# A change to a kernel

A Trainium2 kernel in raw Bass. Each change is traced through the code before it is run; then its result is given, and at the end why.

## The inputs

The reference program's inputs, by name, type and shape:

~~~text
x: float32 [6250, 256]
src: int32 [200000]
dst: int32 [200000]
edge_weight: float32 [200000]
L0_gnn_weight: float32 [256, 256]
L0_gnn_bias: float32 [256]
L0_mix_Wq: float32 [256, 256]
L0_mix_bq: float32 [256]
L0_mix_Wk: float32 [256, 256]
L0_mix_bk: float32 [256]
L0_mix_Wv: float32 [256, 256]
L0_mix_bv: float32 [256]
L0_mix_Wo: float32 [256, 256]
L0_mix_bo: float32 [256]
L0_mix_W1: float32 [256, 1024]
L0_mix_b1: float32 [1024]
L0_mix_W2: float32 [1024, 256]
L0_mix_b2: float32 [256]
L0_mix_ln1_g: float32 [256]
L0_mix_ln1_b: float32 [256]
L0_mix_ln2_g: float32 [256]
L0_mix_ln2_b: float32 [256]
L0_ffn_gamma: float32 [256]
L0_ffn_beta: float32 [256]
L0_ffn_Wr: float32 [256, 8]
L0_ffn_br: float32 [8]
L0_ffn_W1: float32 [8, 256, 512]
L0_ffn_b1: float32 [8, 512]
L0_ffn_W2: float32 [8, 512, 256]
L0_ffn_b2: float32 [8, 256]
~~~

## The kernel

This version passes the check below. Parts that the changes do not touch are left out, as marked.

~~~python
import concourse.bass as bass
from concourse import mybir
from contextlib import ExitStack
F32 = mybir.dt.float32
BF16 = mybir.dt.bfloat16
F16 = mybir.dt.float16
F32R = mybir.dt.float32r
I32 = mybir.dt.int32
I16 = mybir.dt.int16
U32 = mybir.dt.uint32
ALU = mybir.AluOpType
ACT = mybir.ActivationFunctionType
AX = mybir.AxisListType.X
ds = bass.ds
P = 128
# ... lines 16 to 20 left out
DH = D // NH
# ... lines 22 to 27 left out
NB = -(-N // P)
# ... lines 29 to 35 left out
CH = 8
STREAMS = 2
BATCH = JT * CH
NQ = -(-(EDGE_COLS + 1) // BATCH)
# ... lines 40 to 44 left out
RUN = 16
# ... lines 46 to 50 left out
assert (JT * P + NB * (RUN - 1)) // RUN <= KP
# ... lines 52 to 54 left out
ROOM = STREAMS * (RUN - 1)
HALF = 8
UNITS = HALF // 2
NG = (NE + NB * (ROOM + P - 1)) // P
STEPS_G = -(-NG // HALF)
NG = STEPS_G * HALF
# ... lines 61 to 69 left out
NSLOT = NG * P
assert NG % NPART == 0 and NG // NPART <= 512
ZERO_DMAS = 14
assert NSLOT * RECW % (P * ZERO_DMAS) == 0
ZW0 = NSLOT * RECW // (P * ZERO_DMAS)
DUMP = 2048
assert KP * RUN <= DUMP
# ... lines 77 to 103 left out
def wait(eng, sem, value, passed=None):
# ... lines 105 to 108 left out
class Chain:
    def __init__(self, eng, sem, passed=None):
        self.eng, self.sem, self.base, self.off, self.k, self.passed = eng, sem, 0, 0, 0, passed
    def __call__(self, ins, apart=False):
        self.k += 1
        ins.then_inc(self.sem, 1)
        (wait_apart if apart else wait)(self.eng, self.sem, self.off + (self.base + self.k), self.passed)
# ... lines 116 to 118 left out
    def turn(self, i, per):
        self.base, self.off, self.k = self.base + self.k, i * per, 0
    def end_turn(self, per):
        assert self.k == per, (self.k, per)
    def after(self, turns, per):
        self.base, self.off, self.k = self.base + turns * per, 0, 0
def over_turns(eng, chain, first, last, per, body):
    if chain is not None:
        chain.turn(0, 0)
    with eng.Fori(first, last) as i:
        if chain is not None:
            chain.off, chain.k = i * per - first * per, 0
        body(i)
        if chain is not None:
            chain.end_turn(per)
    if chain is not None:
        chain.after(last - first, per)
def over_sort(eng, chain, per, body):
    half = KEPT // 2
    body(0, GB, GB, 2)
    over_turns(eng, chain, 1, half - 1, per, lambda i: body(i, GB, GB, 2))
    body(half - 1, GB, GB, 1)
    over_turns(eng, chain, half, FULL - 1, per, lambda i: body(i, GB, GB, 0))
# ... lines 142 to 148 stand in the diff
    support = nc.dram_tensor("support", (NB * P, D), F32).ap()
    slots = nc.dram_tensor("slots", (NSLOT + STREAMS * DUMP, RECW), BF16).ap()
    xnb = nc.dram_tensor("xnb", (NB * P, D), F32).ap()
    resid = nc.dram_tensor("resid", (NB * P, D), F32).ap()
    routed = nc.dram_tensor("routed", (E * CAP + PT, ZW), F32).ap()
    ctx = ExitStack()
    with ctx:
        def sem(name):
            return ctx.enter_context(nc.semaphore(name))
        def alloc(stack, name, shape, dt=F32):
            return stack.enter_context(nc.sbuf_tensor(name, shape, dt))
        ident = alloc(ctx, "ident", [P, P])
        iota_row = alloc(ctx, "iota_row", [P, P])
        ones = alloc(ctx, "ones", [P, P])
        eps_col = alloc(ctx, "eps_col", [P, 1])
        b1_cols = alloc(ctx, "b1_cols", [P, E, HC])
        ps = [ctx.enter_context(nc.psum_tensor(f"ps{i}", [P, 512], F32)) for i in range(8)]
        early = ExitStack()
        wg_sb = alloc(early, "wg_sb", [P, KC, D])
# ... lines 168 to 171 left out
        w2_sb = alloc(early, "w2_sb", [P, FC, D])
        bkv_b = alloc(early, "bkv_b", [P, 2 * D])
        row_b = alloc(early, "row_b", [P, 7, D])
        bq_col = alloc(early, "bq_col", [P, KC])
        b1_col = alloc(early, "b1_col", [P, FC])
        blockones = alloc(early, "blockones", [P, P])
        mv = alloc(early, "mv", [P, NB, 2])
        rstd = alloc(early, "rstd", [P, NB])
        kvbd = alloc(early, "kvbd", [P, KC, P])
        ksum = alloc(early, "ksum", [P, KC])
        ksel = alloc(early, "ksel", [P, KC, P])
        stats = alloc(early, "stats", [P, GB, 6])
        gmv = alloc(early, "gmv", [P, GB, 2])
        grs = alloc(early, "grs", [P, GB])
        fmv = alloc(early, "fmv", [P, GB, 2])
        frs = alloc(early, "frs", [P, GB])
        gspan = alloc(early, "gspan", [P, 2, NB])
        gcol = alloc(early, "gcol", [P, 1])
        sorting = ExitStack()
# ... lines 191 to 196 stand in the diff
        before = alloc(sorting, "before", [P, JT, JT, CH], BF16)
        fresh = alloc(sorting, "fresh", [P, CH, NB + 1])
        k16 = alloc(sorting, "k16", [P, 2])
        zeros = alloc(sorting, "zeros", [P, 800], BF16)
        bkt = alloc(sorting, "bkt", [P, ECP], BF16)
        fields = alloc(sorting, "fields", [P, NQ * JT, NF, CH], BF16)
        raw = ExitStack()
        ea = alloc(raw, "ea", [P, ECP])
        eb = alloc(raw, "eb", [P, ECP])
        ec = alloc(raw, "ec", [P, ECP])
        ed = alloc(raw, "ed", [P, ECP])
        raw.close()
        marks = alloc(sorting, "marks", [P, JT, MROWS, CH], F16)
        piece = alloc(sorting, "piece", [P, JT, KP, CH], BF16)
        spread = alloc(sorting, "spread", [P, JT, RUN, NF, CH], BF16)
        onehot = [alloc(sorting, f"onehot{k}", [P, JT, NB, CH], BF16) for k in range(2)]
        place = alloc(sorting, "place", [P, JT, RUN, CH], BF16)
        same = alloc(sorting, "same", [P, JT, JT, CH], BF16)
        rec = [alloc(sorting, f"rec{k}", [P, CH, RUN, RECW], BF16) for k in range(2)]
        st_pos = [alloc(sorting, f"st_pos{k}", [P, CH], I32) for k in range(2)]
        tot = alloc(sorting, "tot", [P, STREAMS, NB])
# ... lines 218 to 224 stand in the diff
        reach = alloc(sorting, "reach", [P, CH, NB + 1])
        top_shift = alloc(sorting, "top_shift", [P, CH])
        rank = alloc(sorting, "rank", [P, NB, CH], F16)
        pos_i = alloc(sorting, "pos_i", [P, BATCH], I32)
        low_i = alloc(sorting, "low_i", [P, BATCH], I32)
        low_b = alloc(sorting, "low_b", [P, BATCH], BF16)
        high_b = alloc(sorting, "high_b", [P, BATCH], BF16)
        xin = alloc(sorting, "xin", [P, GB, D])
        xn1 = alloc(sorting, "xn1", [P, GB, D])
        xnT1 = alloc(sorting, "xnT1", [P, KC, GB * P])
        shift1 = alloc(sorting, "shift1", [P, GB])
        sup_sb = alloc(sorting, "sup_sb", [P, GB, D])
        tally = alloc(sorting, "tally", [P, NQ * CH, NB], F16)
        flags = alloc(sorting, "flags", [P, KEPT, JT * NB * CH], BF16)
        blank = alloc(sorting, "blank", [P, ZW0 // RECW, RECW], BF16)
        sorting.close()
        dest_i = alloc(early, "dest_i", [P, NG], I32)
        raws = [alloc(early, f"raws{a}", [P, WT, RECW], BF16) for a in range(2)]
        t_bits = alloc(early, "t_bits", [P, 3, WT], I32)
        t_dst = [alloc(early, f"t_dst{a}", [P, WT], I32) for a in range(2)]
# ... lines 245 to 269 left out
        R = alloc(early, "R", [P, NB + 1, D])
# ... lines 271 to 277 left out
        tok_all = alloc(late, "tok_all", [P, NB], I32)
# ... lines 279 to 294 left out
        run = alloc(late, "run", [P, GB + 1, E])
# ... lines 296 to 298 left out
        pos_r = [alloc(late, f"pos_r{r}", [P, TOPK, GB], I32) for r in range(ZB)]
        tail_f = alloc(late, "tail_f", [P, E])
        tail_i = alloc(late, "tail_i", [P, E], I32)
        filled_i = alloc(late, "filled_i", [P, E], I32)
# ... lines 303 to 310 left out
        expert_i = alloc(late, "expert_i", [P, NPAIR], I32)
        row_i = alloc(late, "row_i", [P, NPAIR], I32)
# ... lines 313 to 338 left out
        z_ready = sem("z_ready")
        oh_done = sem("oh_done")
        oh_read = sem("oh_read")
        tot_done = sem("tot_done")
        gspan_done = sem("gspan_done")
        gcol_done = sem("gcol_done")
        idx_done = sem("idx_done")
        t1v_done = sem("t1v_done")
        op_done = sem("op_done")
        sorted_ = sem("sorted")
        rec_done = sem("rec_done")
        var_done = sem("var_done")
        std_done = sem("std_done")
        xn_done = sem("xn_done")
        tr_done = sem("tr_done")
        trc_done = sem("trc_done")
        kv_done = sem("kv_done")
        kraw_done = sem("kraw_done")
        v_read = sem("v_read")
# ... lines 358 to 363 stand in the diff
        sup_done = sem("sup_done")
        sup_read = sem("sup_read")
        sup_stored = sem("sup_stored")
        kvacc_done = sem("kvacc_done")
        kvbd_done = sem("kvbd_done")
        iota_done = sem("iota_done")
        flags_done = sem("flags_done")
        flags_summed = sem("flags_summed")
        dest_done = sem("dest_done")
        xa_in = sem("xa_in")
        xf_in = sem("xf_in")
        conv_done = sem("conv_done")
        is_low_done = sem("is_low_done")
        hot_done = sem("hot_done")
        kxn_done = sem("kxn_done")
        ktr_done = sem("ktr_done")
        ktrc_done = sem("ktrc_done")
        scale_done = sem("scale_done")
        summed = sem("summed")
# ... lines 383 to 450 left out
        SCAT_ALL = NQ * CH // STREAMS * 16
# ... lines 452 to 454 left out
        def flagged(q, k, kept):
            if kept:
                return flags[:, ds(q, 1), :].rearrange("p a (j b c) -> p (a j) b c", b=NB, c=CH)
# ... lines 458 to 470 left out
        def _(sp):
            split = P * EDGE_COLS
            sp.wait_ge(e_ready, 1)
            for buf, a in ((eb[:, :].bitcast(I32), src), (ea[:, :].bitcast(I32), dst), (ec[:, :], edge_weight)):
# ... lines 475 to 477 left out
            def load_x(to, g, nb, done):
                if nb == GB:
                    sp.dma_start(to[:, :, :], x[ds(g * (GB * P), GB * P), :].rearrange("(t p) d -> p t d", p=P)).then_inc(done, 16)
# ... lines 481 to 486 left out
            for n, a in enumerate((bo, b2, ln1_g, ln1_b, ln2_g, ln2_b, gnn_b)):
# ... lines 488 to 501 left out
            sp.dma_start(R[:, :, :].rearrange("p a d -> p (a d)").bitcast(BF16).rearrange("p (a w) -> p a w", w=800),
                         zeros[:, None, :].to_broadcast([P, (NB + 1) * D // 400, 800])).then_inc(r_zero, 16)
            for s in range(STREAMS):
                sp.wait_ge(scattered[s], SCAT_ALL)
            sp.wait_ge(sup_stored, STORES)
            table = slots[0:NSLOT, :].rearrange("(g p) c -> p g c", p=P)
# ... lines 508 to 524 left out
            def load_expert(e):
                for n, (w, chunks) in enumerate(((eW1, KC), (eW2, HC))):
                    sp.dma_start(w_all[:, e, n, :].rearrange("p (c n) -> p c n", c=chunks),
                                 w[e, :, :].rearrange("(c p) n -> p c n", p=P)).then_inc(weights_in, 16)
            def first_tail_loads():
# ... lines 530 to 536 left out
                for k, a in enumerate((gamma, beta)):
# ... lines 538 to 599 left out
            def load_pair(i):
# ... lines 601 to 610 left out
                sp.dma_start(zt[i % RING][:, :, :], routed[ds(row, PT), :].rearrange("(t p) c -> p t c", p=P)).then_inc(zt_in[i % RING], 16)
            for i in range(AHEAD):
                load_pair(i)
            for i in range(NPAIR):
                k, j = i // STEP, i % STEP
                if i + AHEAD < NPAIR:
                    load_pair(i + AHEAD)
                if i == 1:
                    store_v(LEAD)
                    load_xb(LEAD + 2)
                    load_y(LEAD + 2)
                if k + LEAD < FULL and j == 2:
                    store_v(k + LEAD + 1)
                    load_xb(k + LEAD + 3)
                    load_y(k + LEAD + 3)
            sp.wait_ge(y_added, 32 * NPAIR)
        @block.gpsimd
        def _(pool):
            seq = Chain(pool, pool_seq)
# ... lines 630 to 635 stand in the diff
                      [[1, ZW0 // RECW]], base=0, channel_multiplier=0).then_inc(z_ready, 1)
# ... lines 637 to 642 stand in the diff
            pool.iota(k16[:, 0:1], [[0, 1]], base=0, channel_multiplier=1, allow_small_or_imprecise_dtypes=True)
            pool.iota(iota_b[:, :, :], [[1, NB], [0, CH]], base=0, channel_multiplier=0,
                      allow_small_or_imprecise_dtypes=True).then_inc(consts, 1)
            pool.affine_select(out=ident[:, :], in_=ones[:, :], compare_op=ALU.is_equal, fill=0.0, base=0,
                               pattern=[[-1, P]], channel_multiplier=1)
            pool.iota(iota_k[:, :, :], [[RUN, KP], [0, CH]], base=0, channel_multiplier=0, allow_small_or_imprecise_dtypes=True)
            pool.iota(iota_r[:, :, :], [[1, RUN], [0, CH]], base=0, channel_multiplier=0, allow_small_or_imprecise_dtypes=True)
            pool.memset(before[:, :, :, :], 0.0)
            seq(pool.memset(fresh[:, :, :], 1.0))
            for j in range(1, JT):
                pool.memset(before[:, j, 0:j, :], 1.0)
# ... lines 654 to 661 stand in the diff
            pool.affine_select(out=bv3, in_=bv3, compare_op=ALU.is_ge, fill=0.0, base=DH - 1,
                               pattern=[[DH, P // DH], [0, DH]], channel_multiplier=-1).then_inc(consts, 1)
            pool.wait_ge(slots_zero, 16 * ZERO_DMAS)
            def scatter(q, k):
                wait_apart(pool, idx_done, q + 1, pool_passed)
                for c in range(CH):
                    s = c % STREAMS
                    if c % (CH // 2) == 0:
                        wait_apart(pool, rec_done, q * 2 + (c // (CH // 2) + 1), pool_passed)
                    if c >= STREAMS or not (isinstance(q, int) and q == 0):
                        wait_apart(pool, scattered[s], q * (16 * CH // STREAMS) + 16 * (c // STREAMS), pool_passed)
                    pool.indirect_dma_start(
                        out=slots, out_offset=bass.IndirectOffsetOnAxis(ap=st_pos[k][0:KP, c:c + 1], axis=0),
                        in_=rec[k][0:KP, c, :, :].rearrange("p r f -> p (r f)"), in_offset=None).then_inc(scattered[s], 16)
            def pair(i, nb, nxt, kept):
                for k in range(2):
                    scatter(i * 2 + k, k)
            over_sort(pool, None, 0, pair)
            for s in range(STREAMS):
# ... lines 681 to 683 left out
            pool.iota(iota_x[:, :, :], [[1, P], [0, HALF]], base=0, channel_multiplier=0, allow_small_or_imprecise_dtypes=True)
            pool.iota(iota_g, [[1, NG]], base=0, channel_multiplier=0, allow_small_or_imprecise_dtypes=True).then_inc(iota_done, 1)
# ... lines 686 to 698 left out
            pool.affine_select(out=tri_l[:, :], in_=ones[:, :], compare_op=ALU.is_gt, fill=0.0, base=0,
                               pattern=[[1, P]], channel_multiplier=-1)
            for t in range(2):
                pool.iota(empty[:, t, TOK:TOK + 1].bitcast(I32), [[0, 1]], base=NB * P + t, channel_multiplier=2)
            pool.iota(tok_all[:, :], [[P, NB]], base=0, channel_multiplier=1)
            pool.iota(part_col[:, :], [[0, 1]], base=0, channel_multiplier=2, allow_small_or_imprecise_dtypes=True)
            seq(pool.iota(first_row[:, :], [[CAP, E]], base=0, channel_multiplier=0, allow_small_or_imprecise_dtypes=True))
            pool.sem_inc(const_l, 1)
            pool.dma_start(routed[E * CAP:E * CAP + PT, :].rearrange("(t p) c -> p t c", p=P), empty[:, :, :]).then_inc(empty_in, 16)
            def send(g, first, last):
                pool.wait_ge(place_done, g + 1)
                for n in range(first, min(last, TOPK * blocks(g))):
# ... lines 711 to 714 left out
            def send_tails(first, last):
                pool.wait_ge(tail_done, 1)
                for e in range(first, last):
# ... lines 718 to 720 left out
            def add_pair(i):
# ... lines 722 to 729 left out
                for t in range(2):
                    pool.indirect_dma_start(
                        out=out, out_offset=bass.IndirectOffsetOnAxis(ap=zt[i % RING][:, t, TOK:TOK + 1].bitcast(I32), axis=0),
# ... lines 733 to 752 left out
        def _(pe):
# ... lines 754 to 756 left out
            pe.matmul(counts, lhsT=zeros[:, 0:P], rhs=zeros[:, 0:NB * CH], start=True, stop=False)
            def flat(q, k, j, kept):
                return flagged(q, k, kept)[:, j, :, :].rearrange("p b c -> p (b c)")
            def sum_tally(q):
                pe.wait_ge(tallied, q + 1)
                pe.matmul(counts, lhsT=ident_h[:, :], rhs=tally[:, ds(q * CH, CH), :].rearrange("p c b -> p (c b)"),
                          start=False, stop=False, skip_group_check=True)
            def add_counts(i, kept):
                for k in range(2):
                    pe.wait_ge(oh_done, i * 2 + (k + 1))
                    for j in range(JT):
                        last = pe.matmul(ps[k][:, 0:NB * CH], lhsT=ones_bf[:, :], rhs=flat(i * 2 + k, k, j, kept),
                                         start=(j == 0), stop=(j == JT - 1))
                    last.then_inc(oh_read, 1)
                    if k == 1 or not (isinstance(i, int) and i == 0):
                        sum_tally(i * 2 + (k - 1))
            add_counts(0, True)
            over_turns(pe, None, 1, KEPT // 2, 0, lambda i: add_counts(i, True))
            over_turns(pe, None, KEPT // 2, PAIRS, 0, lambda i: add_counts(i, False))
            sum_tally(NQ - 1)
            pe.matmul(counts, lhsT=zeros[:, 0:P], rhs=zeros[:, 0:NB * CH], start=False, stop=True).then_inc(tot_done, 1)
            pe.wait_ge(consts, 2)
            pe.wait_ge(gspan_done, 1)
            pe.matmul(ps[6][0:NB, 0:1], lhsT=gspan[:, 0, :], rhs=ident[:, 0:1], start=True, stop=True).then_inc(gcol_done, 1)
            def transposes(nb, source, banks, done):
                for c in range(KC):
# ... lines 783 to 793 stand in the diff
            def sort(q, k, halves=(0, 1)):
                if 0 in halves:
                    pe.wait_ge(op_done, q + 1)
                for c in range(halves[0] * (CH // 2), halves[-1] * (CH // 2) + CH // 2):
                    half, o = c // (CH // 2), c % (CH // 2) * (RUN * NF)
                    if o == 0 and not (isinstance(q, int) and q == 0):
                        pe.wait_ge(rec_done, q * 2 + (half - 1))
                    for j in range(JT):
                        last = pe.matmul(ps[2 + half][0:KP, o:o + RUN * NF], lhsT=piece[:, j, :, c], rhs=spread[:, j, :, :, c],
                                         start=(j == 0), stop=(j == JT - 1))
                    if c % (CH // 2) == CH // 2 - 1:
                        last.then_inc(sorted_, 1)
            def products(i, j):
                if j == 0:
                    pe.wait_ge(trc_done, i + 1)
                if j >= 2 or not (isinstance(i, int) and i == 0):
                    pe.wait_ge(sup_read, i * GB + (j - 1))
                for c in range(KC):
                    last = pe.matmul(ps[5 + j % 2][:, 0:D], lhsT=xnT1[:, c, j * P:(j + 1) * P], rhs=wg_sb[:, c, :],
                                     start=(c == 0), stop=(c == KC - 1))
                last.then_inc(sup_done, 1)
            def turn(i, nb):
                pe.wait_ge(xn_done, i + 1)
                if not (isinstance(i, int) and i == 0):
# ... lines 818 to 871 left out
            def accumulate(b):
                n = P if b < NB - 1 else LASTN
                pe.wait_ge(kphi_done, b + 1)
                for c in range(KC):
                    last = pe.matmul(ps[7][:, c * (P + 4):c * (P + 4) + P + 1], lhsT=kphi[0:n, b % 2, c * P:(c + 1) * P],
                                     rhs=vaug[0:n, b % 2, c, 0:P + 1], start=False, stop=False, skip_group_check=True)
# ... lines 878 to 1019 left out
            def down(i, e):
# ... lines 1021 to 1023 left out
                for t in range(2):
                    for f in range(HC):
                        last = pe.matmul(ps[3][:, t * D:(t + 1) * D], lhsT=h_t[q][:, f, t * P:(t + 1) * P],
                                         rhs=w_all[:, ds(e, 1), 1, f * D:(f + 1) * D].rearrange("p e n -> p (e n)"),
# ... lines 1028 to 1047 left out
        def _(act):
            act.wait_ge(z_ready, 2)
            for k in range(ZERO_DMAS):
                act.dma_start(slots[0:NSLOT, :].rearrange("(p a t) c -> a p (t c)", p=P, a=ZERO_DMAS)[k, :, :],
# ... lines 1052 to 1056 left out
            for q in range(NQ):
                act.wait_ge(oh_read, q + 1)
                act.activation(tally[:, q * CH:(q + 1) * CH, :], ps[q % 2][:, 0:NB * CH].rearrange("p (b c) -> p c b", c=CH),
# ... lines 1060 to 1069 left out
            def pack(q, k):
                for half in range(2):
                    act.wait_ge(sorted_, q * 2 + (half + 1))
                    if half == 0 and not (isinstance(q, int) and q < 2):
                        for s in range(STREAMS):
                            act.wait_ge(scattered[s], q * (16 * CH // STREAMS) - 16 * CH // STREAMS)
                    act.activation(rec[k][0:KP, half * (CH // 2):(half + 1) * (CH // 2), :, :],
                                   ps[2 + half][0:KP, 0:CH // 2 * RUN * NF].rearrange("p (c r f) -> p c r f", r=RUN, f=NF),
                                   ACT.Copy).then_inc(rec_done, 1)
            def count(q):
                if not (isinstance(q, int) and q == 0):
                    act.wait_ge(t1v_done, q)
                act.activation(nrun[:, :, 1:NB + 1], tally[:, ds(q * CH, CH), :], ACT.Copy,
                               bias=(RUN - 1) / (2.0 * RUN), scale=1.0 / RUN).then_inc(parted, 1)
                act.wait_ge(parted, q + 1)
                act.activation(nrun[:, :, 1:NB + 1], nrun[:, :, 1:NB + 1], ACT.Copy, bias=WHOLE).then_inc(counted, 1)
            def take(i, j, nb):
                act.wait_ge(sup_done, i * GB + (j + 1))
                if j == 0 and not (isinstance(i, int) and i == 0):
                    act.wait_ge(sup_stored, i * 16)
                act.activation(sup_sb[:, j, :], ps[5 + j % 2][:, 0:D], ACT.Copy).then_inc(sup_read, 1)
                if j == nb - 1:
                    act.wait_ge(sup_read, i * GB + nb)
                    act.dma_start(support[ds(i * (GB * P), nb * P), :].rearrange("(t p) d -> p t d", p=P),
# ... lines 1094 to 1097 left out
            def normalise(i, nb):
                act.wait_ge(scale_done, i + 1)
                if not (isinstance(i, int) and i == 0):
# ... lines 1101 to 1104 left out
            def pair(i, nb, nxt, kept):
                if not (isinstance(i, int) and i == 0):
# ... lines 1107 to 1219 left out
            def take_up(i):
# ... lines 1221 to 1226 left out
                act.activation(w1_sel[q][:, :], w_all[:, ds(e, 1), 0, :].rearrange("p e n -> p (e n)"), ACT.Copy).then_inc(w1_done, 1)
# ... lines 1228 to 1247 left out
        def _(dve):
            seq = Chain(dve, dve_seq, dve_passed)
            srci, dsti, shifted = [e[:, :].bitcast(I32) for e in (eb, ea, ed)]
# ... lines 1251 to 1255 left out
            weight = ec[:, :].bitcast(I32)
            seq(dve.tensor_scalar(out=shifted, in0=srci, scalar1=7, scalar2=None, op0=ALU.logical_shift_right))
            seq(dve.tensor_copy(out=bkt[:, :], in_=shifted))
            dve.tensor_scalar(out=srci, in0=srci, scalar1=P - 1, scalar2=None, op0=ALU.bitwise_and)
            dve.tensor_scalar(out=dsti, in0=dsti, scalar1=16, scalar2=MARK, op0=ALU.logical_shift_left, op1=ALU.bitwise_or)
            seq(dve.tensor_scalar(out=shifted, in0=weight, scalar1=6, scalar2=0x180, op0=ALU.logical_shift_right, op1=ALU.bitwise_and))
            seq(dve.tensor_tensor(out=dsti, in0=dsti, in1=srci, op=ALU.bitwise_or))
            dve.tensor_scalar(out=srci, in0=weight, scalar1=20, scalar2=0xE00, op0=ALU.logical_shift_right, op1=ALU.bitwise_and)
            seq(dve.tensor_tensor(out=dsti, in0=dsti, in1=shifted, op=ALU.bitwise_or))
            seq(dve.tensor_tensor(out=dsti, in0=dsti, in1=srci, op=ALU.bitwise_or))
            seq(dve.tensor_scalar(out=weight, in0=weight, scalar1=LOW_BITS, scalar2=MARK, op0=ALU.bitwise_and, op1=ALU.bitwise_or))
# ... lines 1267 to 1271 left out
            def flag(q, k, n, kept=False):
                if not kept:
                    dve.wait_ge(oh_read, n - 1)
                dve.tensor_tensor(out=flagged(q, k, kept),
                                  in0=bkt[:, ds(q * BATCH, BATCH)].rearrange("p (j c) -> p j c", c=CH)[:, :, None, :].to_broadcast([P, JT, NB, CH]),
                                  in1=iota_b[:, None, :, :].to_broadcast([P, JT, NB, CH]), op=ALU.is_equal).then_inc(oh_done, 1)
            over_turns(dve, None, 0, KEPT // 2, 0, lambda i: [flag(i * 2 + k, k, i * 2 + k, True) for k in range(2)])
            over_turns(dve, None, KEPT // 2, PAIRS, 0, lambda i: [flag(i * 2 + k, k, i * 2 + k) for k in range(2)])
            dve.wait_ge(tot_done, 1)
            seq(dve.tensor_reduce(out=tot[:, :, :], in_=ps[7][:, 0:NB * CH].rearrange("p (i s b) -> p s b i", i=CH // STREAMS, s=STREAMS),
                                  axis=AX, op=ALU.add))
            seq(dve.tensor_tensor(out=gcount[:, :], in0=tot[:, 0, :], in1=tot[:, 1, :], op=ALU.add))
            seq(dve.tensor_scalar(out=gint[:, :], in0=gcount[:, :], scalar1=float(ROOM + P - 1), scalar2=None, op0=ALU.add))
            seq(dve.tensor_scalar(out=gint[:, :], in0=gint[:, :], scalar1=P.bit_length() - 1, scalar2=None, op0=ALU.logical_shift_right))
            seq(dve.tensor_copy(out=gcount[:, :], in_=gint[:, :]))
            seq(dve.tensor_tensor_scan(out=gspan[:, 0, :], data0=ones[:, 0:NB], data1=gcount[:, :], initial=0.0,
                                       op0=ALU.mult, op1=ALU.add))
            dve.tensor_tensor(out=gspan[:, 1, :], in0=gspan[:, 0, :], in1=gcount[:, :], op=ALU.subtract).then_inc(gspan_done, 1)
            dve.wait_ge(gspan_done, 1)
            dve.wait_ge(consts, 2)
# ... lines 1292 to 1314 stand in the diff
            def name_places(q, k):
                if not (isinstance(q, int) and q < 2):
                    for s in range(STREAMS):
                        dve.wait_ge(scattered[s], q * (16 * CH // STREAMS) - 16 * CH // STREAMS)
                dve.tensor_scalar(out=st_pos[k][:, :], in0=top_shift[:, :], scalar1=k16[:, 1:2], scalar2=None,
                                  op0=ALU.add).then_inc(idx_done, 1)
            def position(q, k, kept):
                b3 = bkt[:, ds(q * BATCH, BATCH)].rearrange("p (j c) -> p j c", c=CH)
                dve.tensor_tensor(out=same[:, :, :, :], in0=b3[:, :, None, :].to_broadcast([P, JT, JT, CH]),
                                  in1=b3[:, None, :, :].to_broadcast([P, JT, JT, CH]), op=ALU.is_equal)
                dve.wait_ge(oh_read, q + (NQ + 1))
                dve.scalar_tensor_tensor(out=rank[:, :, :], in0=first[:, :, 0:NB].rearrange("p c b -> p b c"), scalar=float(RUN),
                                         in1=ps[1][:, 0:NB * CH].rearrange("p (b c) -> p b c", c=CH),
                                         op0=ALU.mult, op1=ALU.add).then_inc(t1v_done, 1)
                dve.wait_ge(t1v_done, q + 1)
                seq(dve.tensor_tensor(out=marks[:, :, 0:NB, :], in0=flagged(q, k, kept),
                                      in1=rank[:, None, :, :].to_broadcast([P, JT, NB, CH]), op=ALU.mult))
                seq(dve.tensor_tensor(out=marks[:, :, NB:MROWS, :], in0=same[:, :, :, :], in1=before[:, :, :, :], op=ALU.mult))
                for w in (28, 14, 7):
                    seq(dve.tensor_tensor(out=marks[:, :, 0:w, :], in0=marks[:, :, 0:w, :], in1=marks[:, :, w:2 * w, :], op=ALU.add))
# ... lines 1335 to 1337 left out
                seq(dve.tensor_scalar(out=low_i[:, :], in0=pos_i[:, :], scalar1=RUN - 1, scalar2=None, op0=ALU.bitwise_and))
                dve.tensor_tensor(out=high_b[:, :], in0=pos_i[:, :], in1=low_i[:, :], op=ALU.subtract)
                seq(dve.tensor_copy(out=low_b[:, :], in_=low_i[:, :]))
            def spread_out(q, k):
                if not (isinstance(q, int) and q == 0):
                    dve.wait_ge(sorted_, q * 2)
                low3, high3 = [a[:, :].rearrange("p (j c) -> p j c", c=CH)[:, :, None, :] for a in (low_b, high_b)]
                seq(dve.tensor_tensor(out=place[:, :, :, :], in0=low3.to_broadcast([P, JT, RUN, CH]),
                                      in1=iota_r[:, None, :, :].to_broadcast([P, JT, RUN, CH]), op=ALU.is_equal))
                dve.tensor_tensor(out=piece[:, :, :, :], in0=high3.to_broadcast([P, JT, KP, CH]),
                                  in1=iota_k[:, None, :, :].to_broadcast([P, JT, KP, CH]), op=ALU.is_equal)
                dve.tensor_tensor(out=spread[:, :, :, :, :].rearrange("p j r f c -> p (j r) f c"),
                                  in0=place[:, :, :, :].rearrange("p j r c -> p (j r) c")[:, :, None, :].to_broadcast([P, JT * RUN, NF, CH]),
                                  in1=fields[:, ds(q * JT, JT), :, :].rearrange("p j f c -> p j (f c)")[:, :, None, :].to_broadcast([P, JT, RUN, NF * CH]),
                                  op=ALU.mult).then_inc(op_done, 1)
# ... lines 1353 to 1359 left out
            def normalise(i, nb):
                dve.wait_ge(std_done, i + 1)
                seq(dve.reciprocal(out=frs[:, 0:nb], in_=frs[:, 0:nb]))
                dve.tensor_copy(out=mv[:, ds(i * GB, nb), :], in_=fmv[:, 0:nb, :])
                dve.tensor_copy(out=rstd[:, ds(i * GB, nb)], in_=frs[:, 0:nb])
                dve.scalar_tensor_tensor(out=shift1[:, 0:nb], in0=fmv[:, 0:nb, 0], scalar=-1.0, in1=frs[:, 0:nb],
                                         op0=ALU.mult, op1=ALU.mult).then_inc(scale_done, 1)
# ... lines 1367 to 1390 left out
            over_sort(dve, seq, SORT_SEQ, pair)
            def close_keys():
                dve.wait_ge(kvacc_done, 1)
                for c in range(KC):
                    o = c * (P + 4)
                    seq(dve.tensor_copy(out=ksum[:, c:c + 1], in_=ps[7][:, o + P:o + P + 1]))
                    seq(dve.scalar_tensor_tensor(out=kvbd[:, c, :], in0=bkv_b[:, D + c * P:D + (c + 1) * P], scalar=ksum[:, c:c + 1],
                                                 in1=ps[7][:, o:o + P], op0=ALU.mult, op1=ALU.add))
                    dve.tensor_tensor(out=kvbd[:, c, :], in0=kvbd[:, c, :], in1=blockones[:, :], op=ALU.mult)
                for c in range(KC):
                    last = dve.tensor_scalar(out=ksel[:, c, :], in0=blockones[:, :], scalar1=ksum[:, c:c + 1], scalar2=None, op0=ALU.mult)
# ... lines 1402 to 1404 left out
            def convert(w, lo=0, hi=WT):
                a, n = w % 2, min(hi, NG - w * WT)
                words = raws[a][:, :, :].rearrange("p t c -> p (t c)").bitcast(I32).rearrange("p (t c) -> p t c", c=2)
                w_word, word = words[:, lo:n, 0], words[:, lo:n, 1]
                bits = [t_bits[:, k, lo:n] for k in range(3)]
                weight = t_w[a][:, lo:n].bitcast(I32)
# ... lines 1411 to 1416 left out
                dve.tensor_scalar(out=t_dst[a][:, lo:n], in0=word, scalar1=16, scalar2=0x1FFF, op0=ALU.logical_shift_right,
                                  op1=ALU.bitwise_and).then_inc(dst_done, 1)
                dve.tensor_scalar(out=bits[0], in0=word, scalar1=P - 1, scalar2=None, op0=ALU.bitwise_and)
                dve.tensor_scalar(out=bits[1], in0=word, scalar1=6, scalar2=0x6000, op0=ALU.logical_shift_left, op1=ALU.bitwise_and)
                dve.tensor_scalar(out=bits[2], in0=word, scalar1=9, scalar2=29, op0=ALU.logical_shift_right, op1=ALU.logical_shift_left)
                seq(dve.tensor_scalar(out=weight, in0=w_word, scalar1=LOW_BITS, scalar2=None, op0=ALU.bitwise_and))
# ... lines 1423 to 1426 left out
            def select(s):
# ... lines 1428 to 1431 left out
                dve.tensor_tensor(out=is_low[h][:, :, :], in0=iota_x[:, :, :],
                                  in1=t_low[a][:, None, col:col + HALF].to_broadcast([P, P, HALF]), op=ALU.is_equal).then_inc(is_low_done, 1)
            def carry_on(s):
                _, where = nc.values_load_multi_w_load_instructions(dest_i[0:1, s * HALF:(s + 1) * HALF], [mybir.EngineType.DVE], min_val=0, max_val=NB)
                for q in range(UNITS):
                    for t in range(2):
                        g = s * HALF + q * 2 + t
                        there = R[:, ds(where[q * 2 + t], 1), :].rearrange("p a d -> p (a d)")
# ... lines 1440 to 1444 left out
            def widen_keys(g):
# ... lines 1446 to 1448 left out
                for j in range(blocks(g)):
                    b = g * GB + j
                    last = dve.tensor_scalar(out=xn[:, j, :], in0=xa[:, j, :], scalar1=mv[:, b, 0:1], scalar2=rstd[:, b:b + 1],
                                             op0=ALU.subtract, op1=ALU.mult)
# ... lines 1453 to 1462 left out
            def widen(n, nb):
# ... lines 1464 to 1466 left out
                for j in range(nb):
                    b = n * GB + j
                    last = dve.tensor_scalar(out=xn[:, j, :], in0=xa[:, j, :], scalar1=mv[:, b, 0:1], scalar2=rstd[:, b:b + 1],
                                             op0=ALU.subtract, op1=ALU.mult)
# ... lines 1471 to 1488 left out
            def weigh_heads(n, nb, step):
# ... lines 1490 to 1496 left out
                else:
                    seq(dve.reciprocal(out=attnT[:, 1, 0:T], in_=attnT[:, 1, 0:T]))
                    for hh in range(KC):
                        last = dve.tensor_tensor(out=attnT[:, hh, 0:T], in0=ps[6 + hh][:, 0:T], in1=attnT[:, hh, 0:T], op=ALU.mult)
                    last.then_inc(attn_done, 1)
            def add_halves(nb, to, base, banks):
                for q in range(-(-nb // 2)):
                    w = min(2, nb - 2 * q)
                    last = dve.tensor_tensor(out=to[:, 2 * q:2 * q + w, :], in0=base[:, 2 * q:2 * q + w, :],
                                             in1=ps[banks + q][:, 0:w * D].rearrange("p (t d) -> p t d", d=D), op=ALU.add)
                return last
            def layer_norm(n, nb, t, m, r, std_ready, rows_gb, to):
                dve.wait_ge(std_ready, n + 1)
                seq(dve.reciprocal(out=r[:, 0:nb], in_=r[:, 0:nb]))
                for j in range(nb):
                    last = dve.scalar_tensor_tensor(out=t[:, j, :], in0=t[:, j, :], scalar=m[:, j, 0:1], in1=row_b[:, rows_gb[0], :],
                                                    op0=ALU.subtract, op1=ALU.mult)
                seq(last)
                for j in range(nb):
                    last = dve.scalar_tensor_tensor(out=to[:, j, :], in0=t[:, j, :], scalar=r[:, j:j + 1], in1=row_b[:, rows_gb[1], :],
                                                    op0=ALU.mult, op1=ALU.add)
# ... lines 1518 to 1522 left out
            for s in range(STREAMS):
# ... lines 1524 to 1584 left out
            def read(g):
# ... lines 1586 to 1588 left out
                base = xb[g % 2]
                seq(dve.tensor_tensor(out=base[:, 0:nb, :], in0=R[:, g * GB:g * GB + nb, :], in1=base[:, 0:nb, :], op=ALU.add))
                dve.scalar_tensor_tensor(out=y[k][:, 0:nb, :], in0=base[:, 0:nb, :], scalar=0.0, in1=y[k][:, 0:nb, :],
                                         op0=ALU.max, op1=ALU.add).then_inc(v_done, 1)
            def spread_of(g):
# ... lines 1594 to 1601 left out
                dve.tensor_scalar(out=lrs[:, g % 2, 0:nb], in0=lmv[:, g % 2, 0:nb, 1], scalar1=1.0 + EPS, scalar2=EPS * EPS,
                                  op0=ALU.mult, op1=ALU.add).then_inc(var_t, 1)
            def norm(g):
# ... lines 1605 to 1610 left out
                for j in range(nb):
                    last = dve.scalar_tensor_tensor(out=z[:, j, 0:D], in0=y[g % 3][:, j, :], scalar=lmv[:, k, j, 0:1],
                                                    in1=lrow_b[:, 0, :], op0=ALU.subtract, op1=ALU.mult)
                seq(last)
                for j in range(nb):
                    last = dve.scalar_tensor_tensor(out=z[:, j, 0:D], in0=z[:, j, 0:D], scalar=lrs[:, k, j:j + 1],
                                                    in1=lrow_b[:, 1, :], op0=ALU.mult, op1=ALU.add)
# ... lines 1618 to 1630 left out
            def mark(n):
                nb = blocks(n)
                seq(dve.tensor_copy(out=topf[:, 0:nb, :], in_=topi[:, 0:nb, 0:TOPK]))
                for m in range(TOPK):
                    last = dve.tensor_tensor(out=chosen[:, m, 0:nb, :], in0=iota_row[:, None, 0:E].to_broadcast([P, nb, E]),
                                             in1=topf[:, 0:nb, m:m + 1].to_broadcast([P, nb, E]), op=ALU.is_equal)
# ... lines 1637 to 1639 left out
            def weigh_shares(n):
# ... lines 1641 to 1644 left out
                seq(dve.tensor_tensor(out=gw[:, 0:nb, 3], in0=gw[:, 0:nb, 1], in1=gw[:, 0:nb, 2], op=ALU.mult))
                for m in range(TOPK):
                    last = dve.tensor_tensor(out=share[:, m, 0:nb, :], in0=chosen[:, m, 0:nb, :],
                                             in1=gw[:, 0:nb, 2 + m:3 + m].to_broadcast([P, nb, E]), op=ALU.mult)
                seq(last)
                dve.tensor_tensor(out=z[:, 0:nb, D:D + E], in0=share[:, 0, 0:nb, :], in1=share[:, 1, 0:nb, :], op=ALU.add)
                dve.tensor_copy(out=z[:, 0:nb, TOK].bitcast(I32), in_=tok_all[:, n * GB:n * GB + nb])
            def settle(n):
# ... lines 1653 to 1659 left out
                for m in range(TOPK):
                    last = dve.tensor_tensor(out=pick[:, m, 0:nb, :], in0=chosen[:, m, 0:nb, :], in1=rowpos[:, 0:nb, :], op=ALU.mult)
# ... lines 1662 to 1664 left out
            def list_pairs(first, last):
                n, partial = last - first, last == NPAIR
                seq(dve.tensor_tensor(out=filled_i[:, :], in0=run[:, 0, :], in1=first_row[:, :], op=ALU.subtract))
                if partial:
                    seq(dve.tensor_scalar(out=filled_i[:, :], in0=filled_i[:, :], scalar1=float(PT - 1), scalar2=None, op0=ALU.add))
                seq(dve.tensor_scalar(out=filled_i[:, :], in0=filled_i[:, :], scalar1=PT.bit_length() - 1, scalar2=None,
                                      op0=ALU.logical_shift_right))
                seq(dve.tensor_tensor_scan(out=ends[:, :], data0=ones[:, 0:E], data1=filled_i[:, :], initial=0.0, op0=ALU.mult, op1=ALU.add))
                seq(dve.tensor_tensor(out=ends[:, :], in0=ends[:, :], in1=taken[:, :], op=ALU.subtract))
                dve.scalar_tensor_tensor(out=taken[:, :], in0=ends[:, :], scalar=float(STEP), in1=taken[:, :], op0=ALU.min, op1=ALU.add)
                seq(dve.tensor_tensor(out=start[:, :], in0=filled_i[:, :], in1=ends[:, :], op=ALU.subtract))
                seq(dve.scalar_tensor_tensor(out=start[:, :], in0=start[:, :], scalar=float(PT), in1=first_row[:, :], op0=ALU.mult, op1=ALU.add))
# ... lines 1677 to 1680 left out
                seq(dve.tensor_tensor(out=past[:, 0:n, :], in0=past[:, 0:n, :], in1=leap[:, None, :].to_broadcast([P, n, E]), op=ALU.mult))
# ... lines 1682 to 1684 left out
                dve.tensor_scalar(out=row_i[:, first:last], in0=hops[:, 0:n], scalar1=float(E * CAP), scalar2=None, op0=ALU.min)
                dve.tensor_scalar(out=expert_i[:, first:last], in0=count_e[:, 0:n], scalar1=float(E - 1), scalar2=None,
# ... lines 1687 to 1693 left out
            dve.tensor_scalar(out=step_row[:, :], in0=iota_row[:, 0:NPAIR - LAST], scalar1=float(PT), scalar2=None, op0=ALU.mult)
            dve.memset(taken[:, :], 0.0)
            dve.memset(leap[:, E - 1:E], float(E * CAP))
# ... lines 1697 to 1725 left out
            def choose(i):
# ... lines 1727 to 1732 left out
                dve.tensor_copy(out=b1_sel[q][:, :], in_=b1_cols[:, ds(e, 1), :].rearrange("p e f -> p (e f)")).then_inc(picked, 1)
                return e
            def weigh(i, e):
# ... lines 1736 to 1739 left out
                seq(dve.tensor_tensor(out=y_w[q][:, :, :], in0=ps[3][:, :].rearrange("p (t d) -> p t d", d=D),
                                      in1=b2_b[:, ds(e, 1), :].to_broadcast([P, 2, D]), op=ALU.add))
                for t in range(2):
                    last = dve.tensor_scalar(out=y_w[q][:, t, :], in0=y_w[q][:, t, :], scalar1=zt[i % RING][:, t, D:D + E][:, ds(e, 1)],
                                             scalar2=None, op0=ALU.mult)
# ... lines 1745 to 1793 left out
~~~

## The check

Each version is built for the chip and then run in the instruction-level simulator with its race detector on. The run must end, and the outputs must be finite and agree with the reference within bounds. A version can fail by a data race, a semaphore race, a deadlock, NaN or inf, wrong values, a read of memory that it has not written, or a refusal by the build. The simulator fills memory that was never written with NaN and refuses most reads of bytes that still belong to an earlier tile. The race detector takes semaphore waits and drains, with what follows from them, as order. Queue order serves between TensorE's matmuls and transposes, except in the row-tile case below; on another engine it does not order a compute instruction's write after an earlier compute instruction's read, whatever the distance. It also counts as data races, when nothing orders them, two engines on one PSUM bank and 32-partition quadrant, reads included; two matmuls from different row tiles of one tiling mode into one bank and quadrant; and two Pool instructions in which different Q7 cores both read or both write the same 16 partitions, the cores being counted from each operand's start partition. A wait on an engine's compute instruction covers its earlier compute instructions. Most reads of SBUF or PSUM bytes last written under another tensor's name are refused, padding included.

## Change 1, to the kernel above

~~~diff
--- before.py
+++ after.py
@@ -142,7 +142,8 @@
     body(FULL - 1, GB, 1, 0)
     body(FULL, 1, 0, 0)
     body(FULL + 1, 0, 0, 0)
-SORT_SEQ = 34
+SORT_SEQ = 28
+DIGIT = 2048
 WHOLE = float(1 << 23)
 def program(nc, x, src, dst, edge_weight, gnn_w, gnn_b, Wq, bq, Wk, bk, Wv, bv, Wo, bo,
             W1, b1, W2, b2, ln1_g, ln1_b, ln2_g, ln2_b, gamma, beta, Wr, br, eW1, eb1, eW2, eb2, out):
@@ -191,6 +192,7 @@
         tri_bf = alloc(sorting, "tri_bf", [P, P], BF16)
         ones_bf = alloc(sorting, "ones_bf", [P, P], BF16)
         ident_h = alloc(sorting, "ident_h", [P, P], F16)
+        digit_h = alloc(sorting, "digit_h", [P, P], F16)
         iota_b = alloc(sorting, "iota_b", [P, NB, CH], BF16)
         iota_k = alloc(sorting, "iota_k", [P, KP, CH], BF16)
         iota_r = alloc(sorting, "iota_r", [P, RUN, CH], BF16)
@@ -218,7 +220,9 @@
         gcount = alloc(sorting, "gcount", [P, NB])
         gint = alloc(sorting, "gint", [P, NB], I32)
         gbase = alloc(sorting, "gbase", [P, NB])
-        runs = alloc(sorting, "runs", [P, CH + STREAMS, NB + 1])
+        runs = alloc(sorting, "runs", [P, STREAMS, NB + 1])
+        runs_i = alloc(sorting, "runs_i", [P, 3, STREAMS, NB + 1], I32)
+        runs_h = alloc(sorting, "runs_h", [P, 2, STREAMS, NB + 1], F16)
         nrun = alloc(sorting, "nrun", [P, CH, NB + 1], F32)
         first = alloc(sorting, "first", [P, CH, NB + 1])
         shift = alloc(sorting, "shift", [P, CH, NB + 1])
@@ -358,6 +362,8 @@
         parted = sem("parted")
         counted = sem("counted")
         tallied = sem("tallied")
+        starts_done = sem("starts_done")
+        runs_done = sem("runs_done")
         kexp_done = sem("kexp_done")
         kphi_done = sem("kphi_done")
         acc_done = sem("acc_done")
@@ -630,6 +636,7 @@
             pool.memset(zeros[:, :], 0.0).then_inc(z_ready, 1)
             pool.memset(ones_bf[:, :], 1.0)
             seq(pool.memset(ident_h[:, :], 1.0))
+            seq(pool.memset(digit_h[:, :], float(DIGIT)))
             seq(pool.memset(ones[:, :], 1.0))
             seq(pool.memset(blank[:, :, :], 0.0))
             pool.iota(blank[:, :, :].rearrange("p t c -> p (t c)").bitcast(I16).rearrange("p (t c) -> p t c", c=RECW)[:, :, RECW - 1],
@@ -637,6 +644,8 @@
             pool.affine_select(out=tri_bf[:, :], in_=ones_bf[:, :], compare_op=ALU.is_gt, fill=0.0, base=0,
                                pattern=[[1, P]], channel_multiplier=-1)
             seq(pool.affine_select(out=ident_h[:, :], in_=ident_h[:, :], compare_op=ALU.is_equal, fill=0.0, base=0,
+                                   pattern=[[-1, P]], channel_multiplier=1))
+            seq(pool.affine_select(out=digit_h[:, :], in_=digit_h[:, :], compare_op=ALU.is_equal, fill=0.0, base=0,
                                    pattern=[[-1, P]], channel_multiplier=1))
             pool.iota(iota_row[:, :], [[1, P]], base=0, channel_multiplier=0, allow_small_or_imprecise_dtypes=True)
             pool.iota(k16[:, 1:2], [[0, 1]], base=0, channel_multiplier=RUN, allow_small_or_imprecise_dtypes=True)
@@ -654,8 +663,7 @@
             pool.memset(fresh[:, :, 0:1], 0.0)
             pool.memset(nrun[:, :, 0:1], 0.0)
             for s in range(STREAMS):
-                for c in range(s, CH + STREAMS, STREAMS):
-                    pool.memset(runs[:, c, NB:NB + 1], float(NSLOT + s * DUMP))
+                pool.memset(runs[:, s, NB:NB + 1], float(NSLOT + s * DUMP))
             bv3 = blockones[:, :].rearrange("p (h d) -> p h d", d=DH)
             seq(pool.affine_select(out=bv3, in_=ones[:, :].rearrange("p (h d) -> p h d", d=DH), compare_op=ALU.is_ge,
                                    fill=0.0, base=0, pattern=[[-DH, P // DH], [0, DH]], channel_multiplier=1))
@@ -783,11 +791,30 @@
                     for j in range(nb):
                         last = pe.transpose(ps[banks[c]][:, j * P:(j + 1) * P], source[:, j, c * P:(c + 1) * P], ident[:, :])
                 last.then_inc(done, 1)
+            begins = ps[0][:, 0:CH * (NB + 1)].rearrange("p (c b) -> p c b", b=NB + 1)
+            def first_runs():
+                pe.wait_ge(starts_done, 1)
+                for c in range(0, CH, STREAMS):
+                    for d, place_value in enumerate((ident_h, digit_h)):
+                        pe.matmul(begins[:, c:c + STREAMS, :], lhsT=place_value[:, :], rhs=runs_h[:, d, :, :],
+                                  start=(d == 0), stop=False, skip_group_check=True)
+                for c in range(STREAMS, CH, STREAMS):
+                    last = pe.matmul(begins[:, c:CH, 0:NB], lhsT=ident_h[:, :], rhs=tally[:, 0:CH - c, :],
+                                     start=False, stop=False, skip_group_check=True)
+                last.then_inc(runs_done, 1)
+            def next_runs(q):
+                for c in range(0, CH, STREAMS):
+                    last = pe.matmul(begins[:, :, 0:NB], lhsT=ident_h[:, :], rhs=tally[:, ds(q * CH - (CH - c), CH), :],
+                                     start=False, stop=False, skip_group_check=True)
+                last.then_inc(runs_done, 1)
             def ranks(q, k, kept):
+                if isinstance(q, int) and q == 0:
+                    first_runs()
+                else:
+                    pe.wait_ge(t1v_done, q)
+                    next_runs(q)
                 if not kept:
                     pe.wait_ge(oh_done, q + (NQ + 1 - KEPT))
-                if not (isinstance(q, int) and q == 0):
-                    pe.wait_ge(t1v_done, q)
                 for j in range(JT):
                     last = pe.matmul(ps[1][:, 0:NB * CH], lhsT=tri_bf[:, :], rhs=flat(q, k, j, kept), start=(j == 0), stop=(j == JT - 1))
                 last.then_inc(oh_read, 1)
@@ -1292,23 +1319,25 @@
             seq(dve.tensor_scalar(out=runs[:, 0, 0:NB], in0=gspan[:, 1, :], scalar1=float(P), scalar2=None, op0=ALU.mult))
             seq(dve.scalar_tensor_tensor(out=runs[:, 1, 0:NB], in0=tot[:, 0, :], scalar=float(RUN - 1), in1=runs[:, 0, 0:NB],
                                          op0=ALU.add, op1=ALU.add))
+            seq(dve.tensor_copy(out=runs_i[:, 0, :, :], in_=runs[:, :, :]))
+            dve.tensor_scalar(out=runs_i[:, 1, :, :], in0=runs_i[:, 0, :, :], scalar1=DIGIT - 1, scalar2=None, op0=ALU.bitwise_and)
+            seq(dve.tensor_scalar(out=runs_i[:, 2, :, :], in0=runs_i[:, 0, :, :], scalar1=DIGIT.bit_length() - 1, scalar2=None,
+                                  op0=ALU.logical_shift_right))
+            dve.tensor_copy(out=runs_h[:, :, :, :], in_=runs_i[:, 1:3, :, :]).then_inc(starts_done, 1)
             dve.wait_ge(gcol_done, 1)
             dve.tensor_copy(out=gcol[0:NB, 0:1], in_=ps[6][0:NB, 0:1])
             def bcast3(a, shape):
                 return a.to_broadcast(shape)
             def locate(q):
-                cnt = tally[:, ds(q * CH, CH), :]
                 dve.wait_ge(counted, q + 1)
-                dve.tensor_tensor_scan(out=first[:, :, :].rearrange("p c b -> p (c b)"),
-                                       data0=fresh[:, :, :].rearrange("p c b -> p (c b)"),
-                                       data1=nrun[:, :, :].bitcast(I16).rearrange("p c (b h) -> p (c b) h", h=2)[:, :, 0],
-                                       initial=0.0, op0=ALU.mult, op1=ALU.add)
-                for c in range(0, CH, STREAMS):
-                    seq(dve.tensor_tensor(out=runs[:, c + STREAMS:c + 2 * STREAMS, 0:NB], in0=runs[:, c:c + STREAMS, 0:NB],
-                                          in1=cnt[:, c:c + STREAMS, :], op=ALU.add))
-                seq(dve.scalar_tensor_tensor(out=shift[:, :, :], in0=first[:, :, :], scalar=-float(RUN), in1=runs[:, 0:CH, :],
+                seq(dve.tensor_tensor_scan(out=first[:, :, :].rearrange("p c b -> p (c b)"),
+                                           data0=fresh[:, :, :].rearrange("p c b -> p (c b)"),
+                                           data1=nrun[:, :, :].bitcast(I16).rearrange("p c (b h) -> p (c b) h", h=2)[:, :, 0],
+                                           initial=0.0, op0=ALU.mult, op1=ALU.add))
+                dve.wait_ge(runs_done, q + 1)
+                seq(dve.scalar_tensor_tensor(out=shift[:, :, :], in0=first[:, :, :], scalar=-float(RUN),
+                                             in1=ps[0][:, 0:CH * (NB + 1)].rearrange("p (c b) -> p c b", b=NB + 1),
                                              op0=ALU.mult, op1=ALU.add))
-                dve.tensor_copy(out=runs[:, 0:STREAMS, 0:NB], in_=runs[:, CH:CH + STREAMS, 0:NB])
                 seq(dve.scalar_tensor_tensor(out=reach[:, :, :], in0=first[:, :, :], scalar=k16[:, 0:1], in1=shift[:, :, :],
                                              op0=ALU.is_le, op1=ALU.mult))
                 seq.later(dve.tensor_reduce(out=top_shift[:, :], in_=reach[:, :, :], axis=AX, op=ALU.max))
~~~

### Trace

1. Hunks in order.
 - `SORT_SEQ` goes 34 to 28; `DIGIT = 2048` is added.
 - SBUF: `digit_h` [P,P] F16, `runs` shrunk to [P, STREAMS, NB+1], `runs_i` and `runs_h` added.
 - Semaphores `starts_done` and `runs_done` are added.
 - Pool: memset and affine_select of `digit_h`; the `runs` dump column is set for two streams only.
 - PE: `begins` is a view of ps[0], CH*(NB+1) columns; `first_runs` and `next_runs` are added; `ranks` calls them, and its `t1v_done` wait moves earlier.
 - DVE: `runs` is split into two digits; `locate` drops its four adds and the copy, and reads ps[0].

2. Chain count. The old `locate` had four `seq` adds (c = 0, 2, 4, 6) that are gone, and the scan gains one `seq`. That is a net -3 per locate and -6 per pair of two batches: 34 - 6 = 28. `end_turn` agrees with `SORT_SEQ = 28`.

3. Do the new operands have writers? `digit_h` is filled with 2048.0 (exact in fp16), then masked to the diagonal, each under `seq`. Both come before the Pool's second `consts` increment. DVE waits `consts` 2 before the `runs` block and PE waits for `starts_done`, so the order carries through. The memset of `runs[:, s, NB:NB + 1]` also precedes that increment. `runs_i[:, 1]` has no `seq`, but the wait on the next instruction's increment covers it before `runs_h` is cast. These reads are ordered and initialised.

4. Digits. The low digit is at most 2047 and the high digit is the value shifted right by 11; both are small integers exact in fp16. Low times 1 plus high times 2048 accumulates in fp32, so precision is no fault.

5. Does ps[0] still have a reader when `first_runs` writes? ScalarE reads ps[q % 2] for the tally. The last `sum_tally(NQ - 1)` waits for `tallied`, then `tot_done`, then DVE, then `starts_done`. Those reads are finished. Whether the omitted PE lines of the pair use ps[0] cannot be told from the printed lines.

6. Does `next_runs(q)` overwrite ps[0] while DVE reads it? PE waits `t1v_done` q. The `rank` instruction that raises it is issued in position(q-1), after locate(q-1), and so follows that locate's ps[0] read on DVE. A wait on an engine's compute instruction covers its earlier compute instructions, so the pair is ordered. In the other direction, `dve.wait_ge(runs_done, q + 1)` matches one increment per batch.

7. Cycle of waits? Locate(q) needs ranks(q) on PE, which needs only `t1v_done` q from the previous position before its runs matmuls. The `oh_done` wait comes after them. The printed part shows no cycle.

8. Arithmetic of `next_runs`, at q = 1. The slices begin at chunks 0, 2, 4, 6 and each covers eight. Column c' gains tallies of chunks c', c'+2, c'+4, c'+6, which is the same-stream work from chunk c' up to chunk 8+c'-2. That is the intended sum. The last q reaches chunk q*8+5, inside the tally.

9. Written-bits in `first_runs`. The loop runs c = 0, 2, 4, 6, and each trip issues d = 0 with `start=(d == 0)` into `begins[:, c:c + STREAMS, :]`. All four regions lie in one 2 KiB bank, over all 128 partitions. The Trainium skill's PSUM page states that a first matmul clears the bits of the whole bank across the quadrants it writes, not only its own columns, and leaves the data.
 - c = 0: clears all, sets columns 0-1; d = 1 adds. Data is right.
 - c = 2: clears all, columns 0-1 included; sets 2-3.
 - c = 4: clears all, sets 4-5.
 - c = 6: clears all, sets 6-7.
 The end state has starts stored in all eight chunk columns, but bits set only for chunks 6 and 7.

10. Do the following adds survive that? The first is c = 2: `pe.matmul(begins[:, c:CH, 0:NB], ... rhs=tally[:, 0:CH - c, :], start=False ...)`. Chunks 2-5 have clear bits in columns 0:NB, so the write overwrites: chunk 2 becomes tally[0] instead of start + tally[0]. Chunks 6 and 7 add correctly. The matmul at c = 4 then accumulates on the lost bases of chunks 4 and 5. `skip_group_check=True` does not alter the bits.

11. Later batches. Chunks 0-1 are still right for q = 0, since nothing else touches them. `next_runs(1)` with c = 0 writes all eight with `start=False`; chunks 0-1 have clear bits and their starts are replaced by tallies. From q = 1, chunks 0-5 lack the bucket start for good. Column NB is outside `0:NB`, so its data keeps the dump address.

12. Consequence. `shift` for a bucket is begin - 16*first. Without the start it is small or negative, so the max in `top_shift` is near 0 for valid runs. `st_pos` = that + 16k, which stays inside `slots`: no out-of-bounds access. Most chunks scatter into the low slots and overwrite each other, while the true bucket regions stay mostly blank. Blank slots were filled with finite values and the records are finite, so nothing here makes NaN. Edges are lost or summed in the wrong place.

13. Could it be reported as a race first? Chunks 2 and 3 go through different `scattered[s]` streams with no mutual wait and may now hit the same DRAM rows. That depends on whether the detector resolves indirect addresses, which the printed lines do not show.

14. Weighing. The lost bases in step 10 are certain on every schedule and give finite but wrong aggregation. The stream overlap in step 13 is a possible earlier report. The other new accesses close. The forecast is wrong values.

Verdict before the run: it gives wrong values (chance of passing: 5 in 100).

### Result

The version failed with a data race.

~~~text
RaceCondition: Single-core race (core 0)
WRITE(slots) without proper synchronization with prior op WRITE(slots) that updates scattered0 to 32, but this WRITE only waited on scattered0 >= 16. Both are SDMA packets (numbered per (queue, engine) ring, over the whole run, in the order their producers registered them): prior is packet #2 on SWDGE queue 0 (qPoolDynamic) engine 0; current is packet #3 on SWDGE queue 0 (qPoolDynamic) engine 0: same ring (engine 0), but no packet from #2 up to (not including) #3 carries DMB or WB, and a bit on the later packet itself orders nothing before it. Remedy: DMB or WB on the earlier packet (or one be [cut]
Prior Instruction I-1301 :  PL DMACopy out=[dt.bfloat16@slots_set:[[4, 211968], [1, 4]]] in=[dt.bfloat16@rec0_set+128:[[512, 104], [1, 64]], dt.int32@st_pos0_set+2:[[8, 104], [1, 1]], R[Pool_last_index_1299]] queue=qPoolDynamic mode=Copy oob_is_err=True cce_op=AluOpType.bypass single_packet=False ant_dge_precooked=False  update:S[scattered0]+=16
Current Instruction I-1306 :  PL DMACopy out=[dt.bfloat16@slots_set:[[4, 211968], [1, 4]]] in=[dt.bfloat16@rec0_set+192:[[512, 104], [1, 64]], dt.int32@st_pos0_set+3:[[8, 104], [1, 1]], R[Pool_last_index_1304]] queue=qPoolDynamic mode=Copy oob_is_err=True cce_op=AluOpType.bypass single_packet=False ant_dge_precooked=False  update:S[scattered1]+=16
~~~

## Trying a fix

Steps 9 and 10 found it: `start=(d == 0)` clears the bank's bits four times. Chunks 2 (`scattered0` to 32) and 3 (`scattered1`) therefore lose their bases and meet in `slots`, as step 13 allowed. Only the bank's first matmul may clear.

~~~diff
--- before.py
+++ after.py
@@ -798,5 +798,5 @@
                     for d, place_value in enumerate((ident_h, digit_h)):
                         pe.matmul(begins[:, c:c + STREAMS, :], lhsT=place_value[:, :], rhs=runs_h[:, d, :, :],
-                                  start=(d == 0), stop=False, skip_group_check=True)
+                                  start=(c == 0 and d == 0), stop=False, skip_group_check=True)
                 for c in range(STREAMS, CH, STREAMS):
                     last = pe.matmul(begins[:, c:CH, 0:NB], lhsT=ident_h[:, :], rhs=tally[:, 0:CH - c, :],
~~~

One clear now opens the bank. In each later chunk pair the low digit finds clear bits and overwrites, the high digit adds, and every tally adds to a full start, so the two streams keep apart. No semaphore, count or allocation changes. The remaining risk is a left-out PE line that uses `ps[0]` during the sort, or a stream overlap with another cause; both look less likely than a pass. Chance of passing: 88 in 100.

The patched version passed the check.

The pass confirms that the repeated clears alone stood behind the reported race, and that no left-out PE line disturbs `ps[0]` in this check. It does not show the behaviour on a chip, where the patched version was not run. The patch cures the fault. It adds no wait or instruction and gives up no part of the change. The printed lines show no other place to mend.

## Why change 1 failed

The deciding rule is the one that step 9 takes from the Trainium skill's PSUM page. Its counterpart makes the repair sound: a matmul without the start flag overwrites where the bit is clear and adds where it is set, so one clear can serve several disjoint column ranges.

Before the change, DVE kept `runs` in SBUF, so no written-bit was involved. The streams stayed in disjoint row ranges and needed no mutual wait. A chip would be harmed by the failing version: the bases are lost with no error, and unordered scatters meet.

The trace in hindsight. Steps 9 to 12 reached the real cause. Step 13 named the failing pair, then stopped at "whether the detector resolves indirect addresses, which the printed lines do not show". They settle half of it: in the passing kernel `scatter` issues every DMA with `out=slots`, and neighbouring chunks such as 2 and 3 wait on different `scattered[s]`, with no wait of one on the other. A detector that took the whole of `slots` as the target would have refused that kernel. The message settles the other half: a detector that ignored indirect writes would not have reported this pair, so it compares actual rows.

Step 14 then ranked the race as "a possible earlier report" beneath wrong values. By step 12's own arithmetic chunks of both streams fall near the low rows, and the scatter of batch 0 is issued before any output is compared. The race therefore comes first. The recounts of 28 in step 2 and of the slices in step 8 hold, and the patched version left both as they were.

To carry over. When a fault corrupts addresses that feed scatters kept apart only by their data, ask which unordered writes now meet: that race is reported before any output is compared. For several start matmuls in one PSUM bank followed by accumulation, list which columns still have their bits set.
